# A change to a kernel

A Trainium2 kernel in Tile for eight cores. Each change is traced through the code before it is run; then its result is given, and at the end why.

## The inputs

From the reference program:

~~~python
kernel_name = 'mk_macaron_d1_jaxref_r8_e11100'
~~~

The reference program's inputs, by name, type and shape, before any split over the cores:

~~~text
L0_attn_x: bfloat16 [8, 256, 256]
L0_attn_Wq: bfloat16 [256, 2048]
L0_attn_bq: bfloat16 [2048]
L0_attn_Wk: bfloat16 [256, 2048]
L0_attn_bk: bfloat16 [2048]
L0_attn_Wv: bfloat16 [256, 2048]
L0_attn_bv: bfloat16 [2048]
L0_attn_Wo: bfloat16 [2048, 256]
L0_attn_bo: bfloat16 [256]
L0_ffn_router: bfloat16 [256, 8]
L0_ffn_w_up_gate: bfloat16 [8, 256, 352]
L0_ffn_w_down: bfloat16 [8, 176, 256]
L0_ffn_shared_w_up_gate: bfloat16 [256, 1408]
L0_ffn_shared_w_down: bfloat16 [704, 256]
~~~

## The kernel

This version passes the check below.

~~~python
import concourse.bass as bass
import concourse.tile as tile
from concourse import mybir
BF = mybir.dt.bfloat16
HF = mybir.dt.float16
F32 = mybir.dt.float32
ALU = mybir.AluOpType
AF = mybir.ActivationFunctionType
AX = mybir.AxisListType
NH = 16
SCALE = 1.0 / (128.0 ** 0.5)
CAP = 640.0
GROUP = [list(range(8))]
N_CORES = 8
def input_shard_spec():
    return {"L0_attn_x": (("core_a", "core_b", "hbm"), None, None)}
def kernel(tc: tile.TileContext, ins: dict, outs: list) -> None:
    nc = tc.nc
    V, S, G, T = nc.vector, nc.scalar, nc.gpsimd, nc.tensor
    out = outs[0]
    ET = mybir.EngineType
    def after(ins_, dep):
        tc.add_manual_dep(ins_.ins, dep.ins.name, mybir.DependencyInfo(mybir.DependencyClass.Sync, mybir.DependencyReason.DATA), reason="issue order")
    with (
        tc.tile_pool(name="const", bufs=1) as cp,
        tc.tile_pool(name="wts", bufs=1) as wp,
        tc.tile_pool(name="act", bufs=1) as ap_,
        tc.tile_pool(name="rot", bufs=3) as rp,
        tc.tile_pool(name="small", bufs=2) as sp,
        tc.tile_pool(name="pmm", bufs=5, space=bass.MemoryType.PSUM) as pmm,
        tc.tile_pool(name="pacc", bufs=1, space=bass.MemoryType.PSUM) as pacc,
        tc.tile_pool(name="ptr", bufs=2, space=bass.MemoryType.PSUM) as ptr,
        tc.manual_schedule(engines={ET.PE, ET.DVE, ET.Activation, ET.Pool, ET.SP}),
    ):
        xb = ap_.tile([128, 2, 256], BF, name="xb")
        nc.sync.dma_start(out=xb[:], in_=ins["L0_attn_x"][0].rearrange("(a p) d -> p a d", p=128))
        rt = wp.tile([128, 2, 8], BF, name="rt")
        nc.scalar.dma_start(out=rt[:], in_=ins["L0_ffn_router"].rearrange("(k p) e -> p k e", p=128))
        sgu = wp.tile([128, 2, 1408], BF, name="sgu")
        nc.sync.dma_start(out=sgu[:], in_=ins["L0_ffn_shared_w_up_gate"].rearrange("(k p) f -> p k f", p=128))
        mgu = [wp.tile([128, 8, 352], BF, name=f"mgu{k}") for k in range(2)]
        for k in range(2):
            for e in (0, 4):
                nc.sync.dma_start(
                    out=mgu[k][:, e : e + 4, :],
                    in_=ins["L0_ffn_w_up_gate"][e : e + 4, k * 128 : (k + 1) * 128, :].rearrange("e p f -> p e f"),
                )
        swdh = wp.tile([128, 256], BF, name="swdh")
        nc.scalar.dma_start(out=swdh[64:128, :], in_=ins["L0_ffn_shared_w_down"][640:704])
        bias48 = wp.tile([48, 128], BF, name="bias48")
        for i, n in enumerate(("L0_attn_bq", "L0_attn_bk", "L0_attn_bv")):
            nc.scalar.dma_start(out=bias48[i * 16 : (i + 1) * 16, :], in_=ins[n].rearrange("(h d) -> h d", h=16))
        bo1 = wp.tile([1, 256], BF, name="bo1")
        nc.scalar.dma_start(out=bo1[:], in_=ins["L0_attn_bo"].rearrange("(o d) -> o d", o=1))
        S.preload_act_table(AF.Silu)
        swd = wp.tile([128, 5, 256], BF, name="swd")
        nc.sync.dma_start(out=swd[:], in_=ins["L0_ffn_shared_w_down"][0:640].rearrange("(k p) d -> p k d", p=128))
        mwd = wp.tile([128, 11, 256], BF, name="mwd")
        nc.sync.dma_start(out=mwd[:], in_=ins["L0_ffn_w_down"].rearrange("e i d -> (e i) d").rearrange("(p k) d -> p k d", k=11))
        mg = wp.tile([128, 2, 2, 1408], BF, name="mg")
        sh = wp.tile([128, 2, 2, 64], BF, name="sh")
        warm = cp.tile([128, 512], BF, name="warm")
        V.memset(warm[:], 0.0)
        onesm = cp.tile([128, 128], BF, name="onesm")
        G.memset(onesm[:], 1.0)
        ident = cp.tile([128, 128], HF, name="ident")
        G.affine_select(out=ident[:], in_=onesm[:], pattern=[[-1, 128]], compare_op=ALU.is_equal, fill=0.0, base=0, channel_multiplier=1)
        nhalf = cp.tile([128, 2], F32, name="nhalf")
        G.memset(nhalf[:], -0.5)
        upper = cp.tile([128, 128], BF, name="upper")
        G.affine_select(out=upper[:], in_=onesm[:], pattern=[[1, 128]], compare_op=ALU.is_gt, fill=0.0, base=0, channel_multiplier=-1)
        tri = cp.tile([128, 8], BF, name="tri")
        G.affine_select(out=tri[:], in_=onesm[:, 0:8], pattern=[[1, 8]], compare_op=ALU.is_gt, fill=0.0, base=0, channel_multiplier=-1)
        every_c = [cp.tile([128, 16], BF, name=f"every{i}") for i in range(2)]
        mine_c = [cp.tile([1, 16], BF, name=f"mine{i}") for i in range(2)]
        for i in range(2):
            G.memset(every_c[i][:], 0.0)
            G.memset(mine_c[i][:], 0.0)
        H = ap_.tile([128, 17, 256], HF, name="H")
        def late_consts():
            G.memset(swdh[0:64, :], 0.0)
            G.memset(H[0:64, 16, :], 0.0)
            G.tensor_copy(out=identb[:], in_=ident[:])
            G.affine_select(out=cmask[:], in_=warm[:, 0:128], pattern=[[-1, 128]], compare_op=ALU.is_ge, fill=-1.0e30, base=0, channel_multiplier=1)
        identb = cp.tile([128, 128], BF, name="identb")
        cmask = cp.tile([128, 128], BF, name="cmask")
        pid = V.partition_id()
        rmask = cp.tile([128, 128], BF, name="rmask")
        V.tensor_copy(out=rmask[:], in_=tri[:, bass.ds(pid, 1)].to_broadcast([128, 128]))
        def warm_up(n, dst=None):
            if dst is None:
                dst = pacc.tile([128, 512], F32, name="py")[:]
            for _ in range(n):
                T.matmul(dst, lhsT=warm[:, 0:128], rhs=warm[:], start=True, stop=True)
        warm_up(9)
        class Exchange:
            def __init__(self, outs, sems):
                self.outs = outs
                self.cm = tc.collective(replica_groups=GROUP, shared_outs=[o[:] for o in outs[:2]], sems=sems)
                self.cc = self.cm.__enter__()
            def send(self, i, dst, src, pat):
                inc = self.cc.remote_dma_broadcast_einops(dst, src, remote_sem=self.cc.sems[i], repeat=pat)
                return lambda: self.cc.wait_inc(self.cc.sems[i], inc, acquire=[self.outs[i][:]])
            def close(self):
                self.cm.__exit__(None, None, None)
        class LN:
            def __init__(self, x):
                self.x = x
                self.st = sp.tile([128, 2, 6], F32, name="st")
                self.mv = sp.tile([128, 2, 2], F32, name="mv")
                self.rs = sp.tile([128, 2], F32, name="rs")
                self.hi = ap_.tile([128, 2, 256], HF, name="hi")
                self.hT = ap_.tile([128, 2, 256], HF, name="hT")
            def stats(self, a):
                V.bn_stats(out=self.st[:, a, :], in_=self.x[:, a, :])
                V.bn_aggr(out=self.mv[:, a, :], in_=self.st[:, a, :])
            def rstd(self, a0, a1):
                self.var(a0, a1)
                self.pow_(a0, a1)
            def var(self, a0, a1):
                V.tensor_scalar_add(self.rs[:, a0:a1], self.mv[:, a0:a1, 1], 1e-5)
            def pow_(self, a0, a1):
                G.tensor_tensor(out=self.rs[:, a0:a1], in0=self.rs[:, a0:a1], in1=nhalf[:, a0:a1], op=ALU.pow)
            def norm(self, a, out, eng=V):
                eng.tensor_scalar(out=out, in0=self.x[:, a, :], scalar1=self.mv[:, a, 0:1], scalar2=self.rs[:, a : a + 1], op0=ALU.subtract, op1=ALU.mult)
            def hi_(self, a):
                self.norm(a, self.hi[:, a, :])
            def tr(self, a, eng, src=None, dst=None, between=None):
                self.tr_mm(a, src)
                if between:
                    between()
                self.tr_copy(a, eng, dst)
            def tr_mm(self, a, src=None):
                src = src or self.hi
                self.pt = pt = ptr.tile([128, 2, 128], HF, name="pt")
                for k in range(2):
                    T.transpose(out=pt[:, k, :], in_=src[:, a, k * 128 : (k + 1) * 128], identity=ident[:])
            def tr_copy(self, a, eng, dst=None):
                dst, pt = dst or self.hT, self.pt
                o = dst[:, :, a * 128 : (a + 1) * 128]
                if eng is V:
                    V.tensor_copy(out=o, in_=pt[:])
                else:
                    S.copy(out=o, in_=pt[:])
        def groups(n):
            sh_ = [("s", j) for j in range(5)] + [("h", 0)]
            mo_ = [("m", j) for j in range(11)]
            return [t[i : i + n] for t in (sh_, mo_) for i in range(0, len(t), n)]
        class FFN:
            def __init__(self, idx, ln):
                self.i, self.ln = idx, ln
                self.lo = ap_.tile([128, 2, 256], HF, name="lo")
                self.lT = ap_.tile([128, 2, 256], HF, name="lT")
                self.xf = ap_.tile([128, 2, 256], F32, name="xf")
                self.lg = sp.tile([128, 2, 8], F32, name="lg")
                self.top = sp.tile([128, 2, 8], F32, name="top")
                self.nav = sp.tile([128, 2], F32, name="nav")
                self.th = sp.tile([128, 2, 8], F32, name="th")
                self.sel = sp.tile([128, 2, 8], BF, name="sel")
                self.w = sp.tile([128, 2, 8], F32, name="w")
                self.wx = sp.tile([128, 2, 8, 16], HF, name="wx")
                self.rep = ap_.tile([128, 256], HF, name="rep")
                self.pp = {}
                self.py = {}
            def ug(self, g, a):
                sl, grp = (A0, A1)[a], G4[g]
                p = pmm.tile([128, len(grp), 128], F32, name="ps")
                for i, (kind, j) in enumerate(grp):
                    for k in range(2):
                        T.matmul(p[:, i, :], lhsT=self.lhs(kind, j, 0, k), rhs=self.ln.hT[:, k, sl], start=(k == 0), stop=(k == 1))
                self.pp["g", g, a] = p
            def uu(self, g, a):
                sl, grp = (A0, A1)[a], [t for t in G4[g] if t[0] != "h"]
                p = pmm.tile([128, len(grp), 128], F32, name="ps")
                for i, (kind, j) in enumerate(grp):
                    for k in range(2):
                        T.matmul(p[:, i, :], lhsT=self.lhs(kind, j, 1, k), rhs=self.ln.hT[:, k, sl], start=(k == 0), stop=(k == 1))
                self.pp["u", g, a] = p
            def ua(self, g, a):
                grp = G4[g]
                pg = self.pp["g", g, a]
                sg = rp.tile([128, len(grp), 128], F32, name="sg", bufs=8)
                m = len(grp) - (grp[-1][0] == "h")
                S.activation(out=sg[:, 0:m, :], in_=pg[:, 0:m, :], func=AF.Silu)
                if m < len(grp):
                    S.activation(out=sg[64:128, m, :], in_=pg[0:64, m, :], func=AF.Silu)
                self.pp["s", g, a] = sg
            def ud(self, g, a):
                sl, grp = (A0, A1)[a], G4[g]
                pg, pu, sg = (self.pp.pop((x, g, a)) for x in "gus")
                m = len(grp) - (grp[-1][0] == "h")
                b = grp[0][1] + (11 if grp[0][0] == "s" else 0)
                V.tensor_tensor(out=H[:, b : b + m, sl], in0=pu[:, 0:m, :], in1=sg[:, 0:m, :], op=ALU.mult)
                if m < len(grp):
                    V.tensor_tensor(out=H[64:128, 16, sl], in0=pg[64:128, m, :], in1=sg[64:128, m, :], op=ALU.mult)
            def lo_(self, a, eng=V):
                self.ln.norm(a, self.xf[:, a, :], eng)
                eng.tensor_tensor(out=self.lo[:, a, :], in0=self.xf[:, a, :], in1=self.ln.hi[:, a, :], op=ALU.subtract)
            def lo_tr(self, a, eng, between=None):
                self.ln.tr(a, eng, self.lo, self.lT, between)
            def router(self, a):
                sl = slice(a * 128, (a + 1) * 128)
                pl = ptr.tile([128, 8], F32, name="pt")
                n = 0
                for src in (self.ln.hT, self.lT):
                    for k in range(2):
                        T.matmul(pl[:], lhsT=src[:, k, sl], rhs=rt[:, k, :], start=(n == 0), stop=(n == 3))
                        n += 1
                self.pl = pl
            def count_mm(self):
                self.pc = ptr.tile([128, 8], F32, name="pt")
                for a in range(2):
                    T.matmul(self.pc[:], lhsT=onesm[:], rhs=self.sel[:, a, :], start=(a == 0), stop=(a == 1))
            def count_copy(self):
                return V.tensor_copy(out=mine_c[self.i][0:1, 0:8], in_=self.pc[0:1, :])
            def select(self, a):
                lg, top = self.lg[:, a, :], self.top[:, a, :]
                V.tensor_copy(out=lg, in_=self.pl[:])
                V.max(out=top, in_=lg)
                V.tensor_scalar(out=self.sel[:, a, :], in0=lg, scalar1=top[:, 1:2], scalar2=None, op0=ALU.is_ge)
            def nav_(self):
                V.tensor_tensor(out=self.nav[:], in0=self.top[:, :, 0], in1=self.top[:, :, 1], op=ALU.add)
                V.tensor_scalar_mul(self.nav[:], self.nav[:], -0.5)
            def send(self, ex):
                i = self.i
                ex.send(0, every_c[i][0:8, :], mine_c[i][:], "R p f -> S (R p) f")()
                ex.close()
            def weights(self):
                for a in range(2):
                    S.activation(out=self.th[:, a, :], in_=self.lg[:, a, :], func=AF.Tanh, bias=self.nav[:, a : a + 1])
            def weights2(self):
                V.tensor_scalar(out=self.th[:], in0=self.th[:], scalar1=0.5, scalar2=0.5, op0=ALU.mult, op1=ALU.add)
                V.tensor_tensor(out=self.w[:], in0=self.th[:], in1=self.sel[:], op=ALU.mult)
            def replicate(self):
                pos = ptr.tile([128, 2, 8], F32, name="pt")
                ev = every_c[self.i][:, 0:8]
                T.matmul(pos[:, 0, :], lhsT=upper[:], rhs=self.sel[:, 0, :], start=True, stop=False)
                T.matmul(pos[:, 0, :], lhsT=rmask[:], rhs=ev, start=False, stop=True)
                T.matmul(pos[:, 1, :], lhsT=onesm[:], rhs=self.sel[:, 0, :], start=True, stop=False)
                T.matmul(pos[:, 1, :], lhsT=upper[:], rhs=self.sel[:, 1, :], start=False, stop=False)
                T.matmul(pos[:, 1, :], lhsT=rmask[:], rhs=ev, start=False, stop=True)
                self.pos = pos
            def capacity(self):
                pos = self.pos
                for a in range(2):
                    V.scalar_tensor_tensor(
                        out=self.wx[:, a], in0=pos[:, a, :].unsqueeze(2).to_broadcast([128, 8, 16]), scalar=CAP,
                        in1=self.w[:, a, :].unsqueeze(2).to_broadcast([128, 8, 16]), op0=ALU.is_lt, op1=ALU.mult,
                    )
            def replicate2(self):
                prep = ptr.tile([128, 256], HF, name="pt")
                for a in range(2):
                    T.transpose(out=prep[:, a * 128 : (a + 1) * 128], in_=self.wx[:, a].rearrange("p e q -> p (e q)"), identity=ident[:])
                self.prep = prep
            def replicate3(self, eng=V):
                S.copy(out=self.rep[:], in_=self.prep[:]) if eng is S else V.tensor_copy(out=self.rep[:], in_=self.prep[:])
            def lhs(self, kind, j, g, k):
                if kind == "s":
                    return sgu[:, k, g * 704 + j * 128 : g * 704 + (j + 1) * 128]
                if kind == "h":
                    return sh[:, k].rearrange("p g f -> p (g f)")
                return mg[:, k, g, :].rearrange("p (q k) -> p q k", k=11)[:, :, j]
            def scale(self, grp, sl, eng=V):
                i, n = grp[0][1], len(grp)
                eng.tensor_tensor(
                    out=H[:, i : i + n, sl], in0=H[:, i : i + n, sl],
                    in1=self.rep[:, sl].unsqueeze(1).to_broadcast([128, n, sl.stop - sl.start]), op=ALU.mult,
                )
        SHK, MOK = list(range(11, 17)), list(range(11))
        G4 = groups(4)
        ALL, A0, A1 = slice(0, 256), slice(0, 128), slice(128, 256)
        ex1 = Exchange([every_c[0]], 1)
        ln1 = LN(xb)
        f1 = FFN(0, ln1)
        for a in range(2):
            ln1.stats(a)
            ln1.rstd(a, a + 1)
        def mg_copy(k, e, eng):
            (eng.copy if eng is S else eng.tensor_copy)(
                out=mg[:, k].rearrange("p g (e f) -> p g e f", e=8)[:, :, e : e + 4],
                in_=mgu[k][:, e : e + 4, :].rearrange("p e (g f) -> p g e f", g=2),
            )
        for a in range(2):
            ln1.hi_(a)
        ln1.tr(0, V)
        ln1.tr(1, S)
        wq = wp.tile([128, 2, 2048], BF, name="wq")
        wk = wp.tile([128, 2, 2048], BF, name="wk")
        wv = wp.tile([128, 2, 2048], BF, name="wv")
        wo = wp.tile([128, 16, 256], BF, name="wo")
        def attention_loads(m1):
            d = nc.sync.dma_start(out=wv[:], in_=ins["L0_attn_Wv"].rearrange("(k p) f -> p k f", p=128))
            after(d, m1)
            nc.sync.dma_start(out=wq[:], in_=ins["L0_attn_Wq"].rearrange("(k p) f -> p k f", p=128))
            nc.sync.dma_start(out=wk[:], in_=ins["L0_attn_Wk"].rearrange("(k p) f -> p k f", p=128))
            nc.sync.dma_start(out=wo[:], in_=ins["L0_attn_Wo"].rearrange("(h p) d -> p h d", p=128))
        x1 = ap_.tile([128, 2, 256], F32, name="x1")
        ln2 = LN(x1)
        bT = cp.tile([128, 32], F32, name="bT")
        bvT = cp.tile([128, 16], F32, name="bvT")
        hT = ln2.hT
        QT = ap_.tile([128, 256, 16], HF, name="QT")
        KT = ap_.tile([128, 16, 256], HF, name="KT")
        VV = ap_.tile([128, 2, 2048], HF, name="VV")
        OT = ap_.tile([128, 16, 256], HF, name="OT")
        prod = ap_.tile([128, 16, 256], F32, name="prod")
        boe = cp.tile([128, 256], HF, name="boe")
        x2 = ap_.tile([128, 2, 256], F32, name="x2")
        xo = {"0": ap_.tile([128, 256], BF, name="xo0")}
        for b_ in "ab":
            xo["1" + b_] = ap_.tile([128, 128], BF, name=f"xo1{b_}")
        every = [ap_.tile([128, 8, 256], BF, name="evx0"), ap_.tile([128, 8, 256], BF, name="evx1")]
        ov = out.rearrange("r (a p) d -> a p r d", p=128)
        ln3 = LN(x2)
        f2 = FFN(1, ln3)
        tiles = {}
        OPS = {}
        def evac(eng, o, i):
            S.copy(out=o, in_=i) if eng is S else V.tensor_copy(out=o, in_=i)
        def biases(e):
            pb = tiles.pop("pb")
            V.tensor_copy(out=bT[:], in_=pb[:, 0:32])
            V.tensor_copy(out=bvT[:], in_=pb[:, 32:48])
            V.tensor_scalar_mul(bT[:, 0:16], bT[:, 0:16], SCALE)
        def bv_mul(h0):
            G.tensor_tensor(out=prod[:, h0 : h0 + 8, :], in0=wo[:, h0 : h0 + 8, :], in1=bvT[:, h0 : h0 + 8].unsqueeze(2).to_broadcast([128, 8, 256]), op=ALU.mult)
        def bv_sum(n):
            G.tensor_tensor(out=boe[:].unsqueeze(1) if n == 1 else prod[:, 0:n, :], in0=prod[:, 0:n, :], in1=prod[:, n : 2 * n, :], op=ALU.add)
        def bias_mm(e):
            tiles["pb"] = ptr.tile([128, 48], BF, name="pt")
            T.transpose(out=tiles["pb"][:], in_=bias48[:], identity=identb[0:48, 0:48])
        OPS["pb"] = bias_mm
        OPS["bt"] = biases
        OPS["shc"] = lambda e: G.tensor_copy(out=sh[:], in_=sgu[:].rearrange("p k (g f) -> p k g f", g=2)[:, :, :, 640:704])
        OPS["cst"] = lambda e: late_consts()
        for k_ in range(2):
            for e_ in (0, 4):
                OPS[f"mg{k_}{e_}"] = lambda e, k=k_, x=e_: mg_copy(k, x, e)
        OPS["le"] = lambda e: S.preload_act_table(AF.Exp)
        OPS["b0"] = lambda e: bv_mul(0)
        OPS["b1"] = lambda e: bv_mul(8)
        OPS["b2"] = lambda e: G.tensor_tensor(out=prod[0:1, 0, :], in0=prod[0:1, 0, :], in1=bo1[:], op=ALU.add)
        for n_, nm_ in ((8, "b3"), (4, "b4"), (2, "b5"), (1, "b6")):
            OPS[nm_] = lambda e, n_=n_: bv_sum(n_)
        def stats(ln, a):
            ln.stats(a)
            ln.var(a, a + 1)
        def hi_mm(ln, a):
            ln.tr_mm(a)
            tiles["hi", ln, a] = ln.pt
        def hi_copy(e, ln, a):
            evac(e, ln.hT[:, :, a * 128 : (a + 1) * 128], tiles.pop(("hi", ln, a))[:])
        for p_, ln_ in (("st_", ln2), ("s3_", ln3)):
            for a_ in range(2):
                OPS[f"{p_}{a_}"] = lambda e, ln=ln_, a=a_: stats(ln, a)
        for p_, ln_ in (("pow_", ln2), ("p3_", ln3)):
            for a_ in range(2):
                OPS[f"{p_}{a_}"] = lambda e, ln=ln_, a=a_: ln.pow_(a, a + 1)
        for p_, ln_ in (("hi_", ln2), ("h3_", ln3)):
            for a_ in range(2):
                OPS[f"{p_}{a_}"] = lambda e, ln=ln_, a=a_: ln.hi_(a)
        for p_, ln_ in (("tr_", ln2), ("t3_", ln3)):
            for a_ in range(2):
                OPS[f"{p_}{a_}"] = lambda e, ln=ln_, a=a_: hi_mm(ln, a)
        for p_, ln_ in (("cp_", ln2), ("c3_", ln3)):
            for a_ in range(2):
                OPS[f"{p_}{a_}"] = lambda e, ln=ln_, a=a_: hi_copy(e, ln, a)
        def v_mm(a, c):
            ps = tiles["v", a, c] = pmm.tile([128, 512], F32, name="ps")
            for k in range(2):
                T.matmul(ps[:], lhsT=hT[:, k, a * 128 : (a + 1) * 128], rhs=wv[:, k, c * 512 : (c + 1) * 512], start=(k == 0), stop=(k == 1))
        def half_mm(key, w, a, j):
            ps = tiles[key] = pmm.tile([128, 4, 128], F32, name="ps")
            for i in range(4):
                for k in range(2):
                    T.matmul(ps[:, i, :], lhsT=w[:, k, (j + i) * 128 : (j + i + 1) * 128], rhs=hT[:, k, a * 128 : (a + 1) * 128], start=(k == 0), stop=(k == 1))
        def k_mm(j):
            ps = tiles["k", j] = pmm.tile([128, 2, 256], F32, name="ps")
            for i in range(2):
                for k in range(2):
                    T.matmul(ps[:, i, :], lhsT=wk[:, k, (j + i) * 128 : (j + i + 1) * 128], rhs=hT[:, k, :], start=(k == 0), stop=(k == 1))
        def q_evac(e, a, j):
            ps, sl = tiles.pop(("q", a, j)), slice(a * 128, (a + 1) * 128)
            if e is S:
                for i in range(4):
                    S.activation(out=QT[:, sl, j + i], in_=ps[:, i, :], func=AF.Identity, bias=bT[:, j + i : j + i + 1], scale=SCALE)
            else:
                V.scalar_tensor_tensor(
                    out=QT[:, sl, j : j + 4].rearrange("p t j -> p j t"), in0=ps[:], scalar=SCALE,
                    in1=bT[:, j : j + 4].unsqueeze(2).to_broadcast([128, 4, 128]), op0=ALU.mult, op1=ALU.add,
                )
        def k_evac(e, key, j, n, sl):
            ps = tiles.pop(key)
            if e is S:
                for i in range(n):
                    S.activation(out=KT[:, j + i, sl], in_=ps[:, i, :], func=AF.Identity, bias=bT[:, 16 + j + i : 17 + j + i])
            else:
                V.tensor_tensor(
                    out=KT[:, j : j + n, sl], in0=ps[:], in1=bT[:, 16 + j : 16 + j + n].unsqueeze(2).to_broadcast([128, n, sl.stop - sl.start]), op=ALU.add
                )
        for a_ in range(2):
            for c_ in range(4):
                OPS[f"v{a_}{c_}"] = lambda e, a=a_, c=c_: v_mm(a, c)
                OPS[f"v{a_}{c_}e"] = lambda e, a=a_, c=c_: evac(e, VV[:, a, c * 512 : (c + 1) * 512], tiles.pop(("v", a, c))[:])
                OPS[f"q{a_}_{4 * c_}"] = lambda e, a=a_, c=c_: half_mm(("q", a, 4 * c), wq, a, 4 * c)
                OPS[f"q{a_}_{4 * c_}e"] = lambda e, a=a_, c=c_: q_evac(e, a, 4 * c)
            OPS[f"kh{a_}"] = lambda e, a=a_: half_mm(("kh", a), wk, a, 0)
            OPS[f"kh{a_}e"] = lambda e, a=a_: k_evac(e, ("kh", a), 0, 4, slice(a * 128, (a + 1) * 128))
        for j_ in range(4, 16, 2):
            OPS[f"k{j_}"] = lambda e, j=j_: k_mm(j)
            OPS[f"k{j_}e"] = lambda e, j=j_: k_evac(e, ("k", j), j, 2, ALL)
        class Unit:
            def __init__(self, a, h0):
                self.a, self.h0 = a, h0
                self.n, self.sl = (4, 128) if a == 0 else (2, 256)
            def sc(self, e):
                a, n, sl = self.a, self.n, self.sl
                self.ps = ps = pmm.tile([128, n, sl], F32, name="ps")
                for i in range(n):
                    h = self.h0 + i
                    T.matmul(ps[:, i, :], lhsT=QT[:, 16 * h + 8 * a : 16 * h + 8 * a + 8, :], rhs=KT[:, h, 0:sl], start=True, stop=False)
                    T.matmul(ps[:, i, sl - 128 : sl], lhsT=ident[:], rhs=cmask[:], start=False, stop=True)
            def mx(self, e):
                self.nm_ = sp.tile([128, self.n], F32, name=f"nm{self.a}", bufs=12)
                V.tensor_reduce(out=self.nm_[:], in_=self.ps[:], axis=AX.X, op=ALU.max, negate=True)
            def ex(self, e):
                self.P = rp.tile([128, self.n, self.sl], HF, name="P", bufs=12)
                self.ls = sp.tile([128, self.n], F32, name=f"ls{self.a}", bufs=12)
                for i in range(self.n):
                    S.activation(out=self.P[:, i, :], in_=self.ps[:, i, :], func=AF.Exp, bias=self.nm_[:, i : i + 1], accum_out=self.ls[:, i : i + 1])
            def rc(self, e):
                self.rl = sp.tile([128, self.n], F32, name=f"rl{self.a}", bufs=12)
                V.reciprocal(out=self.rl[:], in_=self.ls[:])
            def nm(self, e):
                if e is G:
                    G.tensor_tensor(out=self.P[:], in0=self.P[:], in1=self.rl[:].unsqueeze(2).to_broadcast([128, self.n, self.sl]), op=ALU.mult)
                    return
                for i in range(self.n):
                    V.tensor_scalar(out=self.P[:, i, :], in0=self.P[:, i, :], scalar1=self.rl[:, i : i + 1], scalar2=None, op0=ALU.mult)
            def tr(self, e):
                self.pt = ptr.tile([128, 4, 128], HF, name="pt")
                Pf = self.P[:].rearrange("p n s -> p (n s)")
                for i in range(4):
                    T.transpose(out=self.pt[:, i, :], in_=Pf[:, i * 128 : (i + 1) * 128], identity=ident[:])
            def pc(self, e):
                self.PT = rp.tile([128, 4, 128], HF, name="PT", bufs=12)
                evac(e, self.PT[:], self.pt[:])
            def av(self, e):
                self.po = pmm.tile([128, 4, 128], F32, name="ps")
                ns = self.a + 1
                for i in range(self.n):
                    h = self.h0 + i
                    for s in range(ns):
                        T.matmul(self.po[:, i, :], lhsT=VV[:, s, h * 128 : (h + 1) * 128], rhs=self.PT[:, i * ns + s, :], start=(s == 0), stop=(s == ns - 1))
            def oe(self, e):
                evac(e, OT[:, self.h0 : self.h0 + self.n, self.a * 128 : (self.a + 1) * 128], self.po[:, 0 : self.n, :])
            def wo(self, e):
                a = self.a
                if "py" not in tiles:
                    tiles["py"] = pacc.tile([128, 2, 256], F32, name="py")
                py, last = tiles["py"][:, a, :], self.h0 + self.n == 16
                for h in range(self.h0, self.h0 + self.n):
                    T.matmul(py, lhsT=OT[:, h, a * 128 : (a + 1) * 128], rhs=wo[:, h, :], start=(a not in started), stop=False)
                    started.add(a)
                if last:
                    T.matmul(py, lhsT=onesm[:], rhs=boe[:], start=False, stop=True)
        started = set()
        for a_ in range(2):
            for h_ in range(0, 16, 4 - 2 * a_):
                u_ = Unit(a_, h_)
                for m_ in ("sc", "mx", "ex", "rc", "nm", "tr", "pc", "av", "oe", "wo"):
                    OPS[f"{m_}{a_}_{h_}"] = getattr(u_, m_)
        HALF = {"": slice(0, 256), "a": slice(0, 128), "b": slice(128, 256)}
        def down_mm(p, key, ks):
            a, d = int(key[0]), HALF[key[1:]]
            if ("dn", p, key) not in tiles:
                tiles["dn", p, key] = (pacc if a == 0 else pmm).tile([128, d.stop - d.start], F32, name="py" if a == 0 else "ps")
                tiles["left", p, key] = 17
            py = tiles["dn", p, key]
            for i in ks:
                rhs = mwd[:, i, d] if i < 11 else (swd[:, i - 11, d] if i < 16 else swdh[:, d])
                tiles["left", p, key] -= 1
                n = tiles["left", p, key]
                T.matmul(py[:], lhsT=H[:, i, a * 128 : (a + 1) * 128], rhs=rhs, start=(n == 16), stop=(n == 0))
        def ffn_resid(p, key, x, o):
            a, d = int(key[0]), HALF[key[1:]]
            V.scalar_tensor_tensor(out=o, in0=tiles["dn", p, key][:], scalar=0.5, in1=x[:, a, d], op0=ALU.mult, op1=ALU.add)
        def lo_copy(e, p, f, a):
            evac(e, f.lT[:, :, a * 128 : (a + 1) * 128], tiles.pop(("lt", p, a))[:])
        def lo_mm(p, f, a):
            f.ln.tr_mm(a, f.lo)
            tiles["lt", p, a] = f.ln.pt
        def router(p, f, a):
            f.router(a)
            tiles["pl", p, a] = f.pl
        def select(p, f, a):
            f.pl = tiles["pl", p, a]
            f.select(a)
        def ffn_ops(p, f, x, outs_):
            for a_ in range(2):
                OPS[f"{p}lo_{a_}"] = lambda e, a=a_: f.lo_(a, e)
                OPS[f"{p}lt_{a_}"] = lambda e, a=a_: lo_mm(p, f, a)
                OPS[f"{p}lc_{a_}"] = lambda e, a=a_: lo_copy(e, p, f, a)
                OPS[f"{p}ro_{a_}"] = lambda e, a=a_: router(p, f, a)
                OPS[f"{p}se_{a_}"] = lambda e, a=a_: select(p, f, a)
                for g_ in range(5):
                    OPS[f"{p}ug{g_}_{a_}"] = lambda e, g=g_, a=a_: f.ug(g, a)
                    OPS[f"{p}uu{g_}_{a_}"] = lambda e, g=g_, a=a_: f.uu(g, a)
                    OPS[f"{p}ua{g_}_{a_}"] = lambda e, g=g_, a=a_: f.ua(g, a)
                    OPS[f"{p}ud{g_}_{a_}"] = lambda e, g=g_, a=a_: f.ud(g, a)
                    OPS[f"{p}ux{g_}_{a_}"] = lambda e, g=g_, a=a_: f.scale(G4[g], (A0, A1)[a], e)
            for k_, o_ in outs_.items():
                OPS[f"{p}dn{k_}"] = lambda e, k=k_: down_mm(p, k, SHK)
                OPS[f"{p}rs_{k_}"] = lambda e, k=k_, o=o_: ffn_resid(p, k, x, o)
                for g_ in (2, 3, 4):
                    OPS[f"{p}dm{g_}_{k_}"] = lambda e, g=g_, k=k_: down_mm(p, k, [j for _, j in G4[g]])
            OPS[p + "cn"] = lambda e: f.count_mm()
            OPS[p + "cc"] = lambda e: f.count_copy()
            OPS[p + "nav"] = lambda e: f.nav_()
            OPS[p + "th"] = lambda e: f.weights()
            OPS[p + "w2"] = lambda e: f.weights2()
            OPS[p + "rp"] = lambda e: f.replicate()
            OPS[p + "wx"] = lambda e: f.capacity()
            OPS[p + "r2"] = lambda e: f.replicate2()
            OPS[p + "rc2"] = lambda e: f.replicate3(e)
        ffn_ops("A", f1, xb, {"0": x1[:, 0, :], "1": x1[:, 1, :]})
        ffn_ops("", f2, x2, {k: o[:] for k, o in xo.items()})
        for a_ in range(2):
            OPS[f"x2_{a_}"] = lambda e, a=a_: V.tensor_tensor(out=x2[:, a, :], in0=tiles["py"][:, a, :], in1=x1[:, a, :], op=ALU.add)
        def counts_send1(e):
            f1.send(ex1)
            tiles["ex2"] = Exchange([every_c[1]], 1)
        OPS["Asnd"] = counts_send1
        OPS["Acc"] = lambda e: attention_loads(f1.count_copy())
        def counts_send(e):
            f2.send(tiles["ex2"])
            tiles["ex"] = Exchange(every + every[1:], 3)
        def first_half(e):
            tiles["ex"].send(0, every[0][:], xo["0"][:], "R p f -> S p R f")()
            nc.sync.dma_start(out=ov[0], in_=every[0][:])
        OPS["g0"] = first_half
        OPS["lt"] = lambda e: S.preload_act_table(AF.Silu)
        OPS["snd"] = counts_send
        SEQ = """
            shc:G Aug1_1:T Aug0_1:T Alo_0:V Alt_0:T Alo_1:V Alc_0:V Auu1_0:T Aua1_1:S Aua0_1:S mg00:S Auu1_1:T Alt_1:T Aug0_0:T cst:G Alc_1:V Aro_1:T
            Aud1_1:V Ase_1:V Aug1_0:T Aro_0:T Auu0_0:T Ase_0:V Acn:T Auu0_1:T Anav:V mg04:G Aua1_0:S Aua0_0:S Acc:V pb:T mg10:G mg14:V Aug3_0:T
            Aud1_0:V Aud0_0:V Aug3_1:T Aua3_0:S Auu2_0:T Ath:S Aud0_1:V Asnd:G Arp:T Aw2:V Aug4_0:T Aua4_0:S Awx:V bt:V Aug2_0:T Auu3_0:T Aud3_0:V
            Auu4_0:T Aua2_0:S Ar2:T Aud4_0:V Aug2_1:T Arc2:S Aud2_0:V Auu3_1:T Auu2_1:T Adn0:T Aux2_0:V Aux4_0:V Adm2_0:T Adm4_0:T Aux3_0:G Aua3_1:S
            Aua2_1:S Adm3_0:T Aud2_1:V Auu4_1:T Aug4_1:T Aud3_1:V Aux2_1:G Aux3_1:G Ars_0:V st_0:V Adn1:T pow_0:G Aua4_1:S Adm3_1:T Adm2_1:T Aud4_1:V
            hi_0:V Aux4_1:V tr_0:T Adm4_1:T cp_0:V Ars_1:V q0_0:T q0_12:T st_1:V pow_1:G q0_4:T q0_0e:V v02:T hi_1:V kh0:T le:S tr_1:T q0_8:T q0_4e:S
            cp_1:V q0_8e:V k6:T v02e:S k6e:V q0_12e:S kh0e:S b0:G q1_8:T k4:T sc1_6:T q1_8e:V q1_0:T k4e:S mx1_6:V sc0_0:T q1_0e:V mx0_0:V ex1_6:S
            ex0_0:S q1_4:T rc1_6:V k8:T q1_4e:V sc0_4:T k12:T k10:T k8e:V mx0_4:V k12e:S rc0_0:V q1_12:T sc1_4:T k10e:V k14:T b1:G q1_12e:V ex0_4:S
            k14e:S v11:T mx1_4:V rc0_4:V ex1_4:S sc1_10:T v11e:S nm1_6:V nm0_0:G v00:T mx1_10:V kh1:T nm0_4:V tr1_6:T v00e:S kh1e:V sc0_12:T ex1_10:S
            v03:T rc1_4:V tr0_0:T sc1_0:T mx0_12:V v03e:V sc0_8:T v10:T rc1_10:V pc0_0:V ex0_12:S av0_0:T v01:T mx1_0:V pc1_6:V tr0_4:T v10e:S oe0_0:S
            mx0_8:V ex1_0:S v01e:V b2:G pc0_4:V nm1_10:V rc1_0:V rc0_12:V sc1_8:T nm1_4:G v12:T mx1_8:V b3:G tr1_4:T sc1_2:T av0_4:T ex0_8:S pc1_4:V
            rc0_8:V wo0_0:T v12e:S mx1_2:V oe0_4:S nm0_12:G v13:T sc1_12:T b4:G ex1_8:S av1_6:T tr0_12:T nm0_8:V tr0_8:T b5:G nm1_0:V wo0_4:T pc0_12:V
            oe1_6:S tr1_0:T rc1_8:V pc0_8:V b6:G nm1_8:V av0_8:T av0_12:T tr1_8:T ex1_2:S pc1_0:V oe0_8:S oe0_12:S rc1_2:V mx1_12:V sc1_14:T pc1_8:V
            tr1_10:T wo0_8:T ex1_12:S mx1_14:V nm1_2:V av1_0:T rc1_12:V ex1_14:S av1_8:T pc1_10:V v13e:S av1_4:T nm1_12:G rc1_14:V wo0_12:T tr1_2:T
            av1_10:T tr1_12:T oe1_8:S oe1_0:S oe1_4:S oe1_10:S x2_0:V pc1_2:V wo1_8:T s3_0:V nm1_14:G pc1_12:V wo1_6:T wo1_0:T p3_0:G tr1_14:T av1_2:T
            lt:S oe1_2:S av1_12:T pc1_14:V wo1_4:T h3_0:V av1_14:T oe1_12:S t3_0:T wo1_10:T lo_0:V c3_0:V wo1_2:T oe1_14:S wo1_12:T wo1_14:T ug2_0:T
            ua2_0:S x2_1:V s3_1:V ug1_0:T p3_1:G uu2_0:T lt_0:T ug0_0:T ud2_0:V ua1_0:S ug3_0:T h3_1:V ua0_0:S uu3_0:T lc_0:S t3_1:T lo_1:V ug4_0:T
            lt_1:T ua3_0:S c3_1:V uu1_0:T lc_1:S ro_0:T ud3_0:V ug4_1:T ro_1:T ua4_0:S se_0:V ug0_1:T se_1:V uu4_0:T ua4_1:S cn:T ua0_1:S nav:V th:S
            cc:V ug3_1:T ud1_0:V uu3_1:T ua3_1:S snd:G uu1_1:T uu0_0:T ud4_0:V uu0_1:T w2:V ud3_1:V rp:T uu4_1:T ud0_0:V wx:V ug2_1:T r2:T ud0_1:V
            rc2:S ux3_0:V ug1_1:T ua1_1:S ux2_0:V ud1_1:V dn0:T dm3_0:T ux4_0:V dm2_0:T dm4_0:T uu2_1:T ud4_1:V rs_0:V ua2_1:S ux4_1:V ud2_1:V ux3_1:G
            dn1a:T dm3_1a:T dn1b:T ux2_1:V dm3_1b:T dm4_1a:T dm2_1a:T dm2_1b:T dm4_1b:T rs_1a:V g0:G rs_1b:V
        """
        ENG = {"T": T, "V": V, "S": S, "G": G}
        for item in SEQ.split():
            name, eng = item.split(":")
            OPS[name](ENG[eng])
        ex3 = tiles["ex"]
        waits = []
        for i, b in enumerate("ab"):
            waits.append(ex3.send(i + 1, every[1][:, :, i * 128 : (i + 1) * 128], xo["1" + b][:], "R p f -> S p R f"))
        for w in waits:
            w()
        ex3.close()
        nc.scalar.dma_start(out=ov[1], in_=every[1][:])
~~~

## The check

Each version is built for the chip and then run in the instruction-level simulator with its race detector on. The run must end, and the outputs must be finite and agree with the reference within bounds. A version can fail by a data race, a semaphore race, a deadlock, NaN or inf, wrong values, a read of memory that it has not written, or a refusal by the build. The simulator fills memory that was never written with NaN and refuses most reads of bytes that still belong to an earlier tile. Tile gives a tile its slot at its first write; tiles of one tag take their slots in the order in which the code first writes them, while other ready work may be reordered; a deadlock over slots is found when the kernel is built.

## Change 1, to the kernel above

~~~diff
--- before.py
+++ after.py
@@ -76,6 +76,9 @@
         for i in range(2):
             G.memset(every_c[i][:], 0.0)
             G.memset(mine_c[i][:], 0.0)
+        boe = cp.tile([128, 256], HF, name="boe")
+        mine_b = cp.tile([1, 256], HF, name="mine_b")
+        G.memset(boe[:], 0.0)
         H = ap_.tile([128, 17, 256], HF, name="H")
         def late_consts():
             G.memset(swdh[0:64, :], 0.0)
@@ -85,6 +88,7 @@
         identb = cp.tile([128, 128], BF, name="identb")
         cmask = cp.tile([128, 128], BF, name="cmask")
         pid = V.partition_id()
+        pid_s = nc.sync.partition_id()
         rmask = cp.tile([128, 128], BF, name="rmask")
         V.tensor_copy(out=rmask[:], in_=tri[:, bass.ds(pid, 1)].to_broadcast([128, 128]))
         def warm_up(n, dst=None):
@@ -224,7 +228,6 @@
             def send(self, ex):
                 i = self.i
                 ex.send(0, every_c[i][0:8, :], mine_c[i][:], "R p f -> S (R p) f")()
-                ex.close()
             def weights(self):
                 for a in range(2):
                     S.activation(out=self.th[:, a, :], in_=self.lg[:, a, :], func=AF.Tanh, bias=self.nav[:, a : a + 1])
@@ -269,7 +272,7 @@
         SHK, MOK = list(range(11, 17)), list(range(11))
         G4 = groups(4)
         ALL, A0, A1 = slice(0, 256), slice(0, 128), slice(128, 256)
-        ex1 = Exchange([every_c[0]], 1)
+        ex1 = Exchange([every_c[0], boe], 2)
         ln1 = LN(xb)
         f1 = FFN(0, ln1)
         for a in range(2):
@@ -288,11 +291,14 @@
         wk = wp.tile([128, 2, 2048], BF, name="wk")
         wv = wp.tile([128, 2, 2048], BF, name="wv")
         wo = wp.tile([128, 16, 256], BF, name="wo")
+        wos = wp.tile([128, 2, 256], BF, name="wos")
+        bvs = cp.tile([128, 2], BF, name="bvs")
         def attention_loads(m1):
             d = nc.sync.dma_start(out=wv[:], in_=ins["L0_attn_Wv"].rearrange("(k p) f -> p k f", p=128))
             after(d, m1)
             nc.sync.dma_start(out=wq[:], in_=ins["L0_attn_Wq"].rearrange("(k p) f -> p k f", p=128))
             nc.sync.dma_start(out=wk[:], in_=ins["L0_attn_Wk"].rearrange("(k p) f -> p k f", p=128))
+            nc.sync.dma_start(out=wos[:], in_=ins["L0_attn_Wo"][bass.ds(pid_s * 256, 256), :].rearrange("(h p) d -> p h d", p=128))
             nc.sync.dma_start(out=wo[:], in_=ins["L0_attn_Wo"].rearrange("(h p) d -> p h d", p=128))
         x1 = ap_.tile([128, 2, 256], F32, name="x1")
         ln2 = LN(x1)
@@ -303,8 +309,6 @@
         KT = ap_.tile([128, 16, 256], HF, name="KT")
         VV = ap_.tile([128, 2, 2048], HF, name="VV")
         OT = ap_.tile([128, 16, 256], HF, name="OT")
-        prod = ap_.tile([128, 16, 256], F32, name="prod")
-        boe = cp.tile([128, 256], HF, name="boe")
         x2 = ap_.tile([128, 2, 256], F32, name="x2")
         xo = {"0": ap_.tile([128, 256], BF, name="xo0")}
         for b_ in "ab":
@@ -322,10 +326,6 @@
             V.tensor_copy(out=bT[:], in_=pb[:, 0:32])
             V.tensor_copy(out=bvT[:], in_=pb[:, 32:48])
             V.tensor_scalar_mul(bT[:, 0:16], bT[:, 0:16], SCALE)
-        def bv_mul(h0):
-            G.tensor_tensor(out=prod[:, h0 : h0 + 8, :], in0=wo[:, h0 : h0 + 8, :], in1=bvT[:, h0 : h0 + 8].unsqueeze(2).to_broadcast([128, 8, 256]), op=ALU.mult)
-        def bv_sum(n):
-            G.tensor_tensor(out=boe[:].unsqueeze(1) if n == 1 else prod[:, 0:n, :], in0=prod[:, 0:n, :], in1=prod[:, n : 2 * n, :], op=ALU.add)
         def bias_mm(e):
             tiles["pb"] = ptr.tile([128, 48], BF, name="pt")
             T.transpose(out=tiles["pb"][:], in_=bias48[:], identity=identb[0:48, 0:48])
@@ -337,11 +337,22 @@
             for e_ in (0, 4):
                 OPS[f"mg{k_}{e_}"] = lambda e, k=k_, x=e_: mg_copy(k, x, e)
         OPS["le"] = lambda e: S.preload_act_table(AF.Exp)
-        OPS["b0"] = lambda e: bv_mul(0)
-        OPS["b1"] = lambda e: bv_mul(8)
-        OPS["b2"] = lambda e: G.tensor_tensor(out=prod[0:1, 0, :], in0=prod[0:1, 0, :], in1=bo1[:], op=ALU.add)
-        for n_, nm_ in ((8, "b3"), (4, "b4"), (2, "b5"), (1, "b6")):
-            OPS[nm_] = lambda e, n_=n_: bv_sum(n_)
+        def bv_slice(e):
+            V.tensor_copy(out=bvs[:], in_=bvT[:, bass.ds(pid * 2, 2)])
+        def bv_mm(e):
+            tiles["pbo"] = ptr.tile([1, 256], F32, name="pt")
+            for h in range(2):
+                T.matmul(tiles["pbo"][:], lhsT=bvs[:, h : h + 1], rhs=wos[:, h, :], start=(h == 0), stop=(h == 1))
+        def bv_sum(e):
+            V.scalar_tensor_tensor(out=mine_b[:], in0=bo1[:], scalar=0.125, in1=tiles.pop("pbo")[:], op0=ALU.mult, op1=ALU.add)
+        def bv_send(e):
+            ex1.send(1, boe[0:8, :], mine_b[:], "R p f -> S (R p) f")()
+            ex1.close()
+            tiles["ex2"] = Exchange([every_c[1]], 1)
+        OPS["bvs"] = bv_slice
+        OPS["bm"] = bv_mm
+        OPS["bc"] = bv_sum
+        OPS["b6"] = bv_send
         def stats(ln, a):
             ln.stats(a)
             ln.var(a, a + 1)
@@ -436,6 +447,9 @@
                     G.tensor_tensor(out=self.P[:], in0=self.P[:], in1=self.rl[:].unsqueeze(2).to_broadcast([128, self.n, self.sl]), op=ALU.mult)
                     return
                 for i in range(self.n):
+                    if e is S:
+                        S.activation(out=self.P[:, i, :], in_=self.P[:, i, :], func=AF.Copy, scale=self.rl[:, i : i + 1])
+                        continue
                     V.tensor_scalar(out=self.P[:, i, :], in0=self.P[:, i, :], scalar1=self.rl[:, i : i + 1], scalar2=None, op0=ALU.mult)
             def tr(self, e):
                 self.pt = ptr.tile([128, 4, 128], HF, name="pt")
@@ -529,11 +543,11 @@
             OPS[f"x2_{a_}"] = lambda e, a=a_: V.tensor_tensor(out=x2[:, a, :], in0=tiles["py"][:, a, :], in1=x1[:, a, :], op=ALU.add)
         def counts_send1(e):
             f1.send(ex1)
-            tiles["ex2"] = Exchange([every_c[1]], 1)
         OPS["Asnd"] = counts_send1
         OPS["Acc"] = lambda e: attention_loads(f1.count_copy())
         def counts_send(e):
             f2.send(tiles["ex2"])
+            tiles["ex2"].close()
             tiles["ex"] = Exchange(every + every[1:], 3)
         def first_half(e):
             tiles["ex"].send(0, every[0][:], xo["0"][:], "R p f -> S p R f")()
@@ -542,27 +556,27 @@
         OPS["lt"] = lambda e: S.preload_act_table(AF.Silu)
         OPS["snd"] = counts_send
         SEQ = """
-            shc:G Aug1_1:T Aug0_1:T Alo_0:V Alt_0:T Alo_1:V Alc_0:V Auu1_0:T Aua1_1:S Aua0_1:S mg00:S Auu1_1:T Alt_1:T Aug0_0:T cst:G Alc_1:V Aro_1:T
-            Aud1_1:V Ase_1:V Aug1_0:T Aro_0:T Auu0_0:T Ase_0:V Acn:T Auu0_1:T Anav:V mg04:G Aua1_0:S Aua0_0:S Acc:V pb:T mg10:G mg14:V Aug3_0:T
-            Aud1_0:V Aud0_0:V Aug3_1:T Aua3_0:S Auu2_0:T Ath:S Aud0_1:V Asnd:G Arp:T Aw2:V Aug4_0:T Aua4_0:S Awx:V bt:V Aug2_0:T Auu3_0:T Aud3_0:V
-            Auu4_0:T Aua2_0:S Ar2:T Aud4_0:V Aug2_1:T Arc2:S Aud2_0:V Auu3_1:T Auu2_1:T Adn0:T Aux2_0:V Aux4_0:V Adm2_0:T Adm4_0:T Aux3_0:G Aua3_1:S
-            Aua2_1:S Adm3_0:T Aud2_1:V Auu4_1:T Aug4_1:T Aud3_1:V Aux2_1:G Aux3_1:G Ars_0:V st_0:V Adn1:T pow_0:G Aua4_1:S Adm3_1:T Adm2_1:T Aud4_1:V
-            hi_0:V Aux4_1:V tr_0:T Adm4_1:T cp_0:V Ars_1:V q0_0:T q0_12:T st_1:V pow_1:G q0_4:T q0_0e:V v02:T hi_1:V kh0:T le:S tr_1:T q0_8:T q0_4e:S
-            cp_1:V q0_8e:V k6:T v02e:S k6e:V q0_12e:S kh0e:S b0:G q1_8:T k4:T sc1_6:T q1_8e:V q1_0:T k4e:S mx1_6:V sc0_0:T q1_0e:V mx0_0:V ex1_6:S
-            ex0_0:S q1_4:T rc1_6:V k8:T q1_4e:V sc0_4:T k12:T k10:T k8e:V mx0_4:V k12e:S rc0_0:V q1_12:T sc1_4:T k10e:V k14:T b1:G q1_12e:V ex0_4:S
-            k14e:S v11:T mx1_4:V rc0_4:V ex1_4:S sc1_10:T v11e:S nm1_6:V nm0_0:G v00:T mx1_10:V kh1:T nm0_4:V tr1_6:T v00e:S kh1e:V sc0_12:T ex1_10:S
-            v03:T rc1_4:V tr0_0:T sc1_0:T mx0_12:V v03e:V sc0_8:T v10:T rc1_10:V pc0_0:V ex0_12:S av0_0:T v01:T mx1_0:V pc1_6:V tr0_4:T v10e:S oe0_0:S
-            mx0_8:V ex1_0:S v01e:V b2:G pc0_4:V nm1_10:V rc1_0:V rc0_12:V sc1_8:T nm1_4:G v12:T mx1_8:V b3:G tr1_4:T sc1_2:T av0_4:T ex0_8:S pc1_4:V
-            rc0_8:V wo0_0:T v12e:S mx1_2:V oe0_4:S nm0_12:G v13:T sc1_12:T b4:G ex1_8:S av1_6:T tr0_12:T nm0_8:V tr0_8:T b5:G nm1_0:V wo0_4:T pc0_12:V
-            oe1_6:S tr1_0:T rc1_8:V pc0_8:V b6:G nm1_8:V av0_8:T av0_12:T tr1_8:T ex1_2:S pc1_0:V oe0_8:S oe0_12:S rc1_2:V mx1_12:V sc1_14:T pc1_8:V
-            tr1_10:T wo0_8:T ex1_12:S mx1_14:V nm1_2:V av1_0:T rc1_12:V ex1_14:S av1_8:T pc1_10:V v13e:S av1_4:T nm1_12:G rc1_14:V wo0_12:T tr1_2:T
-            av1_10:T tr1_12:T oe1_8:S oe1_0:S oe1_4:S oe1_10:S x2_0:V pc1_2:V wo1_8:T s3_0:V nm1_14:G pc1_12:V wo1_6:T wo1_0:T p3_0:G tr1_14:T av1_2:T
-            lt:S oe1_2:S av1_12:T pc1_14:V wo1_4:T h3_0:V av1_14:T oe1_12:S t3_0:T wo1_10:T lo_0:V c3_0:V wo1_2:T oe1_14:S wo1_12:T wo1_14:T ug2_0:T
-            ua2_0:S x2_1:V s3_1:V ug1_0:T p3_1:G uu2_0:T lt_0:T ug0_0:T ud2_0:V ua1_0:S ug3_0:T h3_1:V ua0_0:S uu3_0:T lc_0:S t3_1:T lo_1:V ug4_0:T
-            lt_1:T ua3_0:S c3_1:V uu1_0:T lc_1:S ro_0:T ud3_0:V ug4_1:T ro_1:T ua4_0:S se_0:V ug0_1:T se_1:V uu4_0:T ua4_1:S cn:T ua0_1:S nav:V th:S
-            cc:V ug3_1:T ud1_0:V uu3_1:T ua3_1:S snd:G uu1_1:T uu0_0:T ud4_0:V uu0_1:T w2:V ud3_1:V rp:T uu4_1:T ud0_0:V wx:V ug2_1:T r2:T ud0_1:V
-            rc2:S ux3_0:V ug1_1:T ua1_1:S ux2_0:V ud1_1:V dn0:T dm3_0:T ux4_0:V dm2_0:T dm4_0:T uu2_1:T ud4_1:V rs_0:V ua2_1:S ux4_1:V ud2_1:V ux3_1:G
-            dn1a:T dm3_1a:T dn1b:T ux2_1:V dm3_1b:T dm4_1a:T dm2_1a:T dm2_1b:T dm4_1b:T rs_1a:V g0:G rs_1b:V
+            shc:G Alo_0:V Alo_1:V Aug0_0:T Aug1_1:T Aua0_0:S Auu1_1:T Alt_0:T cst:G Aug0_1:T Alt_1:T mg00:G Alc_0:S Alc_1:S mg10:G Aua1_1:S Aro_0:T
+            Ase_0:V mg04:S Aua0_1:S Aro_1:T Ase_1:V Auu0_0:T Aug1_0:T Acn:T Aua1_0:S Aud1_1:V Anav:V Acc:V pb:T Auu1_0:T Auu0_1:T mg14:V Aud1_0:V bt:V
+            Aug3_1:T Aud0_1:V bvs:V Auu3_0:T Aug4_1:T Aug3_0:T Asnd:G Aud0_0:V Ath:S Aua3_1:S Aua4_1:S Arp:T Auu4_1:T Aw2:V Aug2_0:T Aua3_0:S Awx:V
+            Ar2:T Aud4_1:V Aug4_0:T Aua2_0:S Arc2:V Aua4_0:S Aug2_1:T Auu2_0:T Auu4_0:T Adn0:T Aud3_0:V Auu3_1:T Auu2_1:T Aux4_1:G Aud2_0:V Aud4_0:V
+            Aux3_0:G Aux4_0:V Aux2_0:V Adm3_0:T Adm4_0:T Aud3_1:V Aua2_1:S Aux3_1:G Adm2_0:T Adn1:T Aud2_1:V Adm3_1:T Ars_0:V Aux2_1:G Adm2_1:T
+            Adm4_1:T st_0:V pow_0:G hi_0:V Ars_1:V tr_0:T cp_0:V q0_4:T q0_8:T st_1:V q0_0:T pow_1:G hi_1:V le:S q0_12:T tr_1:T q0_8e:S q0_4e:V kh0:T
+            cp_1:V k6:T q0_12e:V k4:T k14:T kh0e:V q0_0e:S sc0_0:T k6e:S k14e:S q1_4:T k4e:V sc0_4:T mx0_0:V q1_12:T q1_4e:V ex0_0:S mx0_4:V q1_12e:V
+            rc0_0:V q1_8:T sc1_4:T q1_8e:V mx1_4:V k12:T q1_0:T ex0_4:S k12e:S q1_0e:V sc1_6:T nm0_0:G bm:T rc0_4:V bc:V v02:T sc0_12:T mx1_6:V kh1:T
+            mx0_12:V kh1e:V ex1_4:S v02e:S nm0_4:G ex1_6:S v00:T k10:T sc1_2:T v11:T v00e:V sc1_0:T ex0_12:S rc1_4:V b6:G tr0_4:T rc1_6:V tr0_0:T
+            sc1_14:T mx1_2:V ex1_2:S rc0_12:V k10e:V nm1_6:G mx1_0:V k8:T v11e:S v10:T pc0_0:V rc1_2:V ex1_0:S nm1_4:G mx1_14:V k8e:V v13:T tr1_6:T
+            sc1_10:T av0_0:T v10e:S ex1_14:S nm1_2:G pc1_6:V rc1_0:V mx1_10:V nm0_12:G oe0_0:S sc0_8:T mx0_8:V tr1_2:T nm1_0:G rc1_14:V sc1_12:T
+            wo0_0:T v01:T ex1_10:S pc0_4:V pc1_2:V nm1_14:V ex0_8:S tr0_12:T mx1_12:V tr1_0:T v03:T rc0_8:V pc1_0:V v12:T v01e:S v13e:V av0_4:T
+            tr1_4:T ex1_12:S oe0_4:S nm0_8:G sc1_8:T pc0_12:V av1_0:T rc1_12:V v03e:S pc1_4:V v12e:S tr0_8:T mx1_8:V ex1_8:S pc0_8:V wo0_4:T rc1_10:V
+            oe1_0:V av1_6:T nm1_12:G tr1_12:T nm1_10:G av0_8:T av1_2:T av0_12:T rc1_8:V oe0_8:S oe0_12:V pc1_12:S tr1_14:T av1_4:T nm1_8:G wo0_8:T
+            tr1_10:T pc1_14:V wo0_12:T tr1_8:T av1_12:T oe1_2:S pc1_10:V av1_14:T x2_0:V oe1_6:S lt:S s3_0:V p3_0:G oe1_4:S av1_10:T oe1_10:V wo1_6:T
+            pc1_8:S wo1_0:T oe1_12:S h3_0:V av1_8:T wo1_4:T wo1_10:T wo1_2:T oe1_14:S wo1_12:T oe1_8:S t3_0:T lo_0:V wo1_8:T c3_0:V wo1_14:T lt_0:T
+            lc_0:S x2_1:V uu4_0:T ug4_0:T ug0_0:T s3_1:V ug2_0:T ua4_0:S uu2_0:T ud4_0:V p3_1:G ua0_0:S h3_1:V ua2_0:S ug1_0:T ua1_0:S lo_1:V t3_1:T
+            uu3_0:T c3_1:V uu1_0:T ud1_0:V lt_1:T ro_0:T lc_1:S ug2_1:T ro_1:T ua2_1:S ug3_0:T se_0:V ug0_1:T se_1:V ud2_0:V ua3_0:S cn:T ug1_1:T cc:V
+            ud3_0:V snd:G nav:V uu0_0:T ua0_1:S ug3_1:T th:S ud0_0:V uu2_1:T uu0_1:T rp:T uu1_1:T w2:V ud2_1:V ua3_1:S uu3_1:T wx:V r2:T rc2:S ux3_0:G
+            ud0_1:V ux4_0:V ux2_0:V dn0:T ua1_1:S dm4_0:T dm2_0:T dm3_0:T ug4_1:T ux2_1:V ud3_1:V uu4_1:T ud1_1:V dn1a:T ua4_1:S rs_0:V ux3_1:V dn1b:T
+            dm3_1a:T ud4_1:V dm2_1a:T ux4_1:V g0:G dm4_1a:T dm3_1b:T dm4_1b:T dm2_1b:T rs_1a:V rs_1b:V
         """
         ENG = {"T": T, "V": V, "S": S, "G": G}
         for item in SEQ.split():
~~~

### Trace

1. Hunks in order.
   - `boe` moves up; `mine_b` [1,256] HF is new; `G.memset(boe[:], 0.0)` is added.
   - `pid_s` is taken on the sync engine.
   - `FFN.send` loses `ex.close()`.
   - `ex1` now shares `[every_c[0], boe]` with 2 semaphores.
   - `wos`, `bvs` and the `wos` load with row offset `pid_s * 256` are new.
   - `prod`, `bv_mul` and the old `bv_sum` go; `bv_slice`, `bv_mm` (tag `pt`), the new `bv_sum` and `bv_send` come.
   - `Unit.nm` gains a ScalarE branch.
   - `ex2` is opened in `bv_send` and closed in `counts_send`.
   - `SEQ` is reordered over all PSUM tags.

2. Is the arithmetic the same? Before, `boe` held per-partition terms that `lhsT=onesm[:], rhs=boe[:]` summed over 128 partitions. Now core c computes heads 2c and 2c+1: `bvT[:, bass.ds(pid * 2, 2)]` covers columns 0..1 for core 0, 6..7 for core 3, 14..15 for core 7. `wos` holds rows 0..255, 768..1023 and 1792..2047 of Wo, split `(h p)`, so `wos[:, h, :]` is head 2c+h. The two matmuls give [1,256]. `scalar=0.125` over eight cores restores `bo1` once. Rows 0..7 of `boe` hold eight partials and rows 8..127 hold zero, so the ones-matmul gives the full bias. The extra bf16 and fp16 roundings are small. Values agree.

3. Operands. `bv_mm` has bf16 operands and an fp32 output of 1 KiB, inside one bank. `bv_sum` is a VectorE operation with only one PSUM input, `pbo`; the Trainium skill's PSUM page allows VectorE at most one. `boe` and `mine_b` are both HF, so the DMA does no cast. The ScalarE `nm` branch is never called: every `nm` item is `:G` or `:V`.

4. Who writes each new byte before its read? `bvT` comes from `bt:V`, listed before `bvs:V`; `pb:T` precedes `bt`, and `cst:G` has written `identb`. `wos` is loaded inside `Acc`, before `bm:T`. `bc:V` follows `bm` and `b6:G` follows `bc`. `wo0_12` and `wo1_14`, the readers of `boe`, come after `b6`. Every byte has a writer.

5. Could a peer's row land in `boe` before the local memset? The memset precedes `ex1 = Exchange([every_c[0], boe], 2)`, and `shared_outs=[o[:] for o in outs[:2]]` includes `boe`. It stands as `every_c[0]` does: zeroed, then announced as a shared output. The arriving rows are taken by `acquire=[self.outs[i][:]]` with i=1. `mine_b` is written once and never reused, so the outgoing read has no later writer.

6. Semaphores: send 0 uses `sems[0]`, send 1 uses `sems[1]`, each once with its own wait. `ex1` is closed after the second wait. `ex2` opens in `b6`, before `snd:G` needs it; `counts_send` closes it before opening `ex`. No count is shared, and each collective closes before the next opens.

7. Does the GpSimd wait in `b6` form a cycle? Each core issues its send before waiting. What that send needs, `bc`, needs `bm`, `bvs`, `wos` and `bo1`; none of these depends on a GpSimd item after `b6`. `nm1_6:G` and later ones only wait behind it.

8. Tag `pt`, 2 slots. Suspicion: `tr0_4`, `tr0_0`, then `tr1_6`, while `pc0_4:V` is listed after `pc1_6:V`. A strict rotation would make `tr1_6` wait for `pc0_4`, behind `pc1_6`, which needs `tr1_6`. Slots, however, come from a free pool. The passing order shows it: `sc1_14` is eight first writes from `sc1_2` in `pmm`, strict rotation would give it `v13`'s slot, and `v13e:S` is listed after `ex1_14:S`. So `tr1_6` takes what `pc0_0` frees. Live counts elsewhere: `bm` 1 then 0 after `bc`; `tr1_2` 2; `tr1_0` 2; `tr1_4` 2; `tr1_8` 2; `ro_1` 2 after `lc_1`; `rp` 1; `r2` 1. Never above 2.

9. Tag `pmm`, 5 slots, counted in list order. First FFN: `Aug3_0` reaches 5 (`uu0_0`, `ug3_1`, `uu3_0`, `ug4_1`, `ug3_0`), then `Aud0_0` and the `Aua` items free three; `Auu2_1` reaches 5, then falls. `Adn1` makes 2. Attention: `k14` 5, `kh1` 5, `v11` 5 then `v00e` frees one, `sc1_0` 5, `ex0_12` frees one, `sc1_14` 5, `av0_0` 5, `v01` 5, `v12` 5; every release that precedes the next first write is listed earlier. Second FFN: `uu1_1` 5, `dn1b` 3. No first write needs a sixth slot. `py` has one: `Ars_0` precedes `wo0_0`, and `x2_1` precedes `dn0`.

10. Moved reads. `QT[:, 16 * h + 8 * a : ...]` takes tokens, all 16 j: `sc0_0` needs all four `q0_*e`, which precede it, and `kh0e`. `sc0_4` has `k4e` and `k6e`; `sc0_12` has all `q1_*e`, `k12e`, `k14e`; `sc1_2` has `kh1e`; `sc0_8` has `k8e` and `k10e`. `av0_4` has `v01e`, `av1_0` has `v00e` and `v10e`, `av1_12` has `v03e` and `v13e`, `av1_10` has `v12e`. The four `mg` copies precede `Aug3_1`; `Aux` and `ux` items precede their `dm`. All ordered.

11. Accumulation. `last` is fixed to heads 12 (a=0) and 14 (a=1): `wo0_12` and `wo1_14` are last of their halves. Both halves of `py` share one bank; a=1's start clears bits after a=0 has stopped, and the skill's PSUM page says bits, not data, are cleared. Each down group counts 6+4+4+3 = 17. It holds.

12. Nothing found fails. The riskiest new access is the peers' write into the memset `boe`, closed by the memset preceding `Exchange([every_c[0], boe], 2)` and by the acquire on `outs[1]`. What remains is the builder's handling of the longer-open collective. The forecast is a pass.

Verdict before the run: it passes the check (chance of passing: 86 in 100).

### Result

The version passed the check.

## Why change 1 passed

A near version failed with a data race:

~~~text
concourse.bass_interp.WorkerRaceCondition: Worker process crashed during simulation: 1 (exit code 1), 2 (exit code 1), 3 (exit code 1), 4 (exit code 1), 5 (exit code 1), 6 (exit code 1), 7 (exit code 1), 8 (exit code 1)
Worker 1 raised bass_rust.RaceCondition: Multi-core race on boe_174: prior op issued by core 0, current op issued by core 5 (detected on core 0)
WRITE(boe_174) without proper synchronization with prior op WRITE(boe_174) which is core 0 Pool instruction #19, but this WRITE is only synchronized with core 0 Pool instructions through #17.
[cut]
~~~

From that version to this one (the hunks that bear on the fault; 2 others are left out):

~~~diff
--- before.py
+++ after.py
@@ -77,8 +77,10 @@
             G.memset(every_c[i][:], 0.0)
             G.memset(mine_c[i][:], 0.0)
+        boe = cp.tile([128, 256], HF, name="boe")
+        mine_b = cp.tile([1, 256], HF, name="mine_b")
+        G.memset(boe[:], 0.0)
         H = ap_.tile([128, 17, 256], HF, name="H")
         def late_consts():
             G.memset(swdh[0:64, :], 0.0)
-            G.memset(boe[:], 0.0)
             G.memset(H[0:64, 16, :], 0.0)
             G.tensor_copy(out=identb[:], in_=ident[:])
~~~

The weak spot is `boe`, now a buffer that peers write. It must be zero in rows 8 to 127, because `lhsT=onesm[:], rhs=boe[:]` sums all 128 partitions, so each core clears it locally. A peer may push its row as soon as a core has entered `Exchange([every_c[0], boe], 2)` and so offered `boe`. This version issues `G.memset(boe[:], 0.0)` beside the clears of `every_c`, before that entry.

The near version had the memset inside `late_consts`, run by `cst:G` in `SEQ`, after `ex1` was open. Its message names a WRITE issued by core 5 against core 0's Pool write #19, with synchronization only through Pool #17. Write #19 is that memset: the only other write of `boe` that Pool issues is the push in `b6`, far later in its queue. The message does not name #17; two `pow` operations of `ln1`, `shc:G` and the clear of `swdh` stand between the entry and the memset, so #17 can lie after the entry, covered by another signal. Opening the collective orders only what precedes it; a later memset needs another signal before a peer's push, and the message says that none reached #19.

That rule comes from the code together with the message. On the reading side, `wait_inc` executes nothing, but `acquire=[self.outs[i][:]]` makes the later reads of `boe`, in `wo0_12` and `wo1_14`, wait for all 16 increments. Whether the near version's memset would erase a peer's row on a chip was not run.

The trace in hindsight. The forecast was right. Step 5 decided it: it asked whether a peer's row could land before the memset and closed that with the memset's place ahead of `Exchange`.

On step 7: `wait_inc` without `block_collective=True` itself puts no wait on Pool; later accesses to `boe` wait.

Step 8 is false in "eight first writes from `sc1_2`": in the old `SEQ`, `sc1_14` is the seventh after it (`av0_4`, `v13`, `sc1_12`, `av1_6`, `av0_8`, `av0_12`, `sc1_14`). The slot of `v13` and the argument stand.

Step 2 is false in "extra bf16": `bvT` holds bf16 values copied from `bias48`, so the copy into `bvs` rounds nothing; only the fp16 rounding of `mine_b` is new.

The result settles step 12's doubt about keeping the collective open longer.

To carry over. When a local buffer becomes a collective's shared output, check that its local clearing is issued before the collective is entered, and follow helper functions to the point where they are called, not where they are written.
